# A change to a kernel

A Trainium2 kernel in raw Bass. Each change is traced through the code before it is run; then its result is given, and at the end why.

## The inputs

From the reference program:

~~~python
kernel_name = 'mk_flamingo_gated_d2_seqx_r8_715ac1'
~~~

The reference program's inputs, by name, type and shape:

~~~text
x: float32 [8, 128, 256]
ctx_2048: float32 [8, 128, 256]
g_xattn: float32 [2]
g_ffn: float32 [2]
L0_xattn_Wq: float32 [256, 256]
L0_xattn_bq: float32 [256]
L0_xattn_Wk: float32 [256, 256]
L0_xattn_bk: float32 [256]
L0_xattn_Wv: float32 [256, 256]
L0_xattn_bv: float32 [256]
L0_xattn_Wo: float32 [256, 256]
L0_xattn_bo: float32 [256]
L0_ffn_router_w: float32 [256, 8]
L0_ffn_gate_w: float32 [8, 256, 512]
L0_ffn_up_w: float32 [8, 256, 512]
L0_ffn_down_w: float32 [8, 512, 256]
L1_xattn_q_w: float32 [256, 256]
L1_xattn_q_b: float32 [256]
L1_xattn_k_w: float32 [256, 256]
L1_xattn_k_b: float32 [256]
L1_xattn_v_w: float32 [256, 256]
L1_xattn_v_b: float32 [256]
L1_xattn_k_img_w: float32 [256, 256]
L1_xattn_k_img_b: float32 [256]
L1_xattn_v_img_w: float32 [256, 256]
L1_xattn_v_img_b: float32 [256]
L1_xattn_o_w: float32 [256, 256]
L1_xattn_o_b: float32 [256]
L1_xattn_norm_q_w: float32 [256]
L1_xattn_norm_k_w: float32 [256]
L1_xattn_norm_k_img_w: float32 [256]
L1_ffn_ln1_w: float32 [256]
L1_ffn_ln2_w: float32 [256]
L1_ffn_wq: float32 [256, 2048]
L1_ffn_wk: float32 [256, 2048]
L1_ffn_wv: float32 [256, 2048]
L1_ffn_wo: float32 [2048, 256]
L1_ffn_gate_w: float32 [16, 256]
L1_ffn_eg_w: float32 [16, 176, 256]
L1_ffn_eu_w: float32 [16, 176, 256]
L1_ffn_ed_w: float32 [16, 256, 176]
L1_ffn_sg_w: float32 [352, 256]
L1_ffn_su_w: float32 [352, 256]
L1_ffn_sd_w: float32 [256, 352]
~~~

## The kernel

This version passes the check below. Parts that the changes do not touch are left out, as marked.

~~~python
from contextlib import ExitStack
import concourse.bass as bass
from concourse import mybir
F32 = mybir.dt.float32
F32R = mybir.dt.float32r
BF16 = mybir.dt.bfloat16
ALU = mybir.AluOpType
ACT = mybir.ActivationFunctionType
AX = mybir.AxisListType
B, S, D = 8, 128, 256
P = 128
T = B * S
C = D // P
XH, XD = 16, 16
AH, AD = 16, 128
E0, I0 = 8, 512
E1, I1, SI = 16, 176, 352
TOPK = 6
HALF = T // 2
# ... lines 20 to 26 stand in the diff
    def __init__(self, eng, sem):
        self.eng, self.sem, self.base, self.n = eng, sem, 0, 0
    def link(self, ins):
        self.n += 1
        ins.then_inc(self.sem, 1)
        self.eng.wait_ge(self.sem, self.base + self.n)
    def leave(self, start, steps, count):
        assert self.n == steps, (self.n, steps)
        self.base, self.n = start + count * steps, 0
def after(eng, sem, n):
    if isinstance(n, int) and n <= 0:
        return
    eng.wait_ge(sem, n)
def build(nc, ctx_d, x_d, wx_d, vec_d, gate_d, rw0_d, rw1_d, moe0_d, moe1_d, attn_d, out_d):
    stack = ExitStack()
    with stack:
        def sb(name, shape, dt=F32, where=None):
            return (where or stack).enter_context(nc.sbuf_tensor(name, shape, dt))
        def sem(name):
            return stack.enter_context(nc.semaphore(name))
        PS = stack.enter_context(nc.psum_tensor("PS", [P, 8, 512], F32))
        X = sb("X", [P, B, D])
        WX = [sb(f"WX{i}", [P, C, 4 * D]) for i in range(2)]
        head_rows = sb("head_rows", [P, HT])
        vecs = sb("vecs", [P, len(VEC), D])
        gates = sb("gates", [P, 4])
        tg = sb("tg", [P, 4])
        ident = sb("ident", [P, P])
        identb = sb("identb", [P, P], BF16)
# ... lines 56 to 65 stand in the diff
        rstd = sb("rstd", [P, B])
        mhalf = sb("mhalf", [P, B])
# ... lines 68 to 73 stand in the diff
        cT = [sb(f"cT{i}", [P, C, S], where=a) for i in range(2)]
        kvs = sb("kvs", [P, 2 * D], where=a)
# ... lines 76 to 81 left out
        probT = sb("probT", [P, XH, S], where=a)
        mx = sb("mx", [P, XH], where=a)
        rden = sb("rden", [P, XH], where=a)
        cx = sb("cx", [P, XH, XD], where=a)
# ... lines 86 to 94 stand in the diff
        wh = [sb(f"wh{i}", [P, 3 * D], F32R, f) for i in range(2)]
        wl = [sb(f"wl{i}", [P, 3 * D], F32R, f) for i in range(2)]
# ... lines 97 to 101 left out
        lg = sb("lg", [P, B, E1], where=f)
        pr = sb("pr", [P, B, E1], where=f)
        wk = sb("wk", [P, B, E1], where=f)
        cw = sb("cw", [P, B, E1 + 2], where=f)
        cr = sb("cr", [P, B, E1 + 2], where=f)
        top8 = sb("top8", [P, B, 8], where=f)
        red = sb("red", [P, B], where=f)
        cw3 = sb("cw3", [P, B, 3, 32], BF16, f)
        fxn = [sb(f"fxn{i}", [P, D], where=f) for i in range(2)]
# ... lines 111 to 126 left out
        rsum = sb("rsum", [P, B], where=g)
        causal = sb("causal", [P, S], where=g)
# ... lines 129 to 134 stand in the diff
        pool_turns, stats_done, rstd_done = sem("pool_turns"), sem("stats_done"), sem("rstd_done")
        dve_chain, pool_chain = sem("dve_chain"), sem("pool_chain")
        phase_end = sem("phase_end")
        class Xs:
            def __init__(s, n):
# ... lines 140 to 148 left out
                s.normed = sem(f"x{n}_normed")
# ... lines 150 to 154 left out
        class Fs:
            def __init__(s, n):
# ... lines 157 to 159 left out
                s.tlo = sem(f"f{n}_tlo")
                s.lg_done = sem(f"f{n}_lg_done")
                s.lg_out = sem(f"f{n}_lg_out")
                s.ex_done = sem(f"f{n}_ex_done")
# ... lines 164 to 166 left out
                s.w_in = sem(f"f{n}_w_in")
                s.w_in1 = sem(f"f{n}_w_in1")
                s.w_split = sem(f"f{n}_w_split")
                s.g_done = sem(f"f{n}_g_done")
                s.u_done = sem(f"f{n}_u_done")
                s.c_done = sem(f"f{n}_c_done")
                s.d_done = sem(f"f{n}_d_done")
                s.silu_done = sem(f"f{n}_silu_done")
# ... lines 175 to 178 left out
                s.acc_done = sem(f"f{n}_acc_done")
                s.y_out = sem(f"f{n}_y_out")
                s.yt_done = sem(f"f{n}_yt_done")
# ... lines 182 to 188 stand in the diff
            sem(k) for k in ("aw_split", "ring_done", "ring_act", "ring_dve", "ahi_done"))
        masked, aexp_done, norm_done, wo_done = (sem(k) for k in ("masked", "aexp_done", "norm_done", "wo_done"))
        ay_out, ayt_done, ay_free = (sem(k) for k in ("ay_out", "ayt_done", "ay_free"))
        block = stack.enter_context(nc.Block())
        def pool_wait(pool, sm_, n):
            after(pool, sm_, n)
            if not isinstance(n, int):
                pool.sem_inc(pool_turns, 1)
        def barrier(eng, k):
            eng.drain().then_inc(phase_end, 1)
            eng.wait_ge(phase_end, 5 * k)
# ... lines 200 to 217 left out
        def xattn_pe(pe, L):
# ... lines 219 to 239 left out
            def scores(par, j):
# ... lines 241 to 373 left out
        def ln_stats(dve, ch, src, use):
            for b in range(B):
                i = nc.vector.bn_stats(st[:, b, :], src[:, b, :])
            ch.link(i)
            for b in range(B):
                i = nc.vector.bn_aggr(mv[:, b, :], st[:, b, :])
            ch.link(i)
            nc.vector.tensor_scalar(ms[:, :].unsqueeze(2), mv[:, :, 1:2], LN_EPS, None, ALU.add).then_inc(stats_done, 1)
            dve.wait_ge(rstd_done, use)
        def ln_scale(out, src, b):
            return nc.vector.tensor_scalar(out, src, mv[:, b, 0:1], rstd[:, b:b + 1], ALU.subtract, ALU.mult)
        def power(pool, use):
            pool.wait_ge(stats_done, use)
            nc.gpsimd.tensor_tensor(rstd[:, :], ms[:, :], mhalf[:, :], ALU.pow).then_inc(rstd_done, 1)
# ... lines 388 to 460 left out
        def xattn_pool(pool, L):
            s = xs[L]
            def norm(b, part, src, ready):
                base = 6 * b + 3 * part
# ... lines 465 to 469 left out
                nc.gpsimd.tensor_tensor(src, src, vec(("nk1", "nq1")[part]), ALU.mult).then_inc(s.normed, 1)
                pool.sem_inc(s.pool_steps, 1)
# ... lines 472 to 490 left out
        def xattn_sp(sp, L):
# ... lines 492 to 505 stand in the diff
                after(pe, lo_done, b - 1)
                for c in range(C):
                    m = nc.tensor.transpose(PS[:, b % 2, c * P:(c + 1) * P], src[b % 2][:, c * P:(c + 1) * P], ident[:, :])
                m.then_inc(done, 1)
        def columns_act(act, done, hi_done):
            for b in range(B):
                act.wait_ge(done, b + 1)
                nc.scalar.activation(tT[:, :, b * S:(b + 1) * S], PS[:, b % 2, 0:D].rearrange("p (c s) -> p c s", c=C), ACT.Copy)
                nc.scalar.activation(tTh[:, :, b * S:(b + 1) * S], PS[:, b % 2, 0:D].rearrange("p (c s) -> p c s", c=C), ACT.Copy).then_inc(hi_done, 1)
        def columns_lo(dve, b, hi_done, lo_done):
            dve.wait_ge(hi_done, b + 1)
            split_lo(tTl[:, :, b * S:(b + 1) * S], PS[:, b % 2, 0:D].rearrange("p (c s) -> p c s", c=C), tTh[:, :, b * S:(b + 1) * S]).then_inc(lo_done, 1)
        def route_pe(pe, L):
# ... lines 519 to 522 left out
            for b in range(B):
                pe.wait_ge(s.tlo, b + 1)
                for c in range(C):
                    m = nc.tensor.matmul(PS[:, 2, b * E1:b * E1 + n], tT[:, c, b * S:(b + 1) * S], rw[:, c, lo_:hi_], start=(c == 0), stop=(c == C - 1))
            m.then_inc(s.lg_done, 1)
# ... lines 528 to 532 left out
        def route_act(act, L):
            s = fs[L]
            n = (E0, E1)[L]
            act.wait_ge(s.lg_out, 1)
            nc.scalar.activation(pr[:, :, 0:n], lg[:, :, 0:n], ACT.Exp, scale=(-1.0, 1.0)[L]).then_inc(s.ex_done, 1)
            act.wait_ge(s.ct_done, 1)
            nc.scalar.activation(cwT[:, :], PS[0:rows, 3, :].bitcast(BF16), ACT.Copy).then_inc(s.cwt_ready, 1)
        def route_dve(dve, L, ch):
# ... lines 541 to 544 left out
            def wide(x):
                return x.unsqueeze(2).broadcast_to([P, B, n])
# ... lines 547 to 581 stand in the diff
                if part == 2:
                    last.then_inc(s.cw_done, 1)
                    break
                ch.link(last)
                ch.link(v.tensor_tensor(cr[:, :, 0:full], src, cw3[:, :, part, 0:full], ALU.subtract))
                src = cr[:, :, 0:full]
        def loop_tiles(eng, J, body):
            body(0, 0, 0)
            body(1, 1, 0)
            pairs = (J - 2) // 2
# ... lines 592 to 602 left out
        def experts_pe(pe, L, J):
# ... lines 604 to 606 left out
            def down(u, half, par):
                pe.wait_ge(s.lo_done, u + 1)
                for c in range(C):
                    w0 = 2 * D + c * P
                    m = three(pe, acc(half, c), wh[par][:, w0:w0 + P], wl[par][:, w0:w0 + P], hhh[half][:, :], hhl[half][:, :], False, False, skip_group_check=True)
                m.then_inc(s.d_done, 1)
            def tile(j, par, cnt):
                pe.wait_ge(s.w_split, 3 * j + 3)
                for half in range(2):
                    u = 2 * j + half
                    t0 = half * HALF
                    for mat, bank, done, free in ((0, 0, s.g_done, s.silu_done), (1, 1, s.u_done, s.a_done)):
                        after(pe, free, u)
                        for c in range(C):
                            w0 = mat * D + c * P
# ... lines 622 to 633 left out
        def experts_act(act, L, J):
            s = fs[L]
            def tile(j, par, cnt):
                for half in range(2):
                    u = 2 * j + half
                    act.wait_ge(s.g_done, u + 1)
                    after(act, s.a_done, u - 1)
                    nc.scalar.activation(act_s[half][:, :], PS[:, 0, :], ACT.Silu).then_inc(s.silu_done, 1)
                    act.wait_ge(s.h_done, u + 1)
                    after(act, s.d_done, u - 1)
                    nc.scalar.activation(hhh[half][:, :], hh[half][:, :], ACT.Copy).then_inc(s.hi_done, 1)
            loop_tiles(act, J, tile)
        def experts_dve(dve, L, J):
            s = fs[L]
            def tile(j, par, cnt):
                for half in range(2):
                    u = 2 * j + half
                    dve.wait_ge(s.u_done, u + 1)
                    dve.wait_ge(s.silu_done, u + 1)
                    nc.vector.tensor_tensor(act_s[half][:, :], act_s[half][:, :], PS[:, 1, :], ALU.mult).then_inc(s.a_done, 1)
                    dve.wait_ge(s.a_done, u + 1)
                    dve.wait_ge(s.c_done, u + 1)
                    nc.vector.tensor_tensor(hh[half][:, :], act_s[half][:, :], PS[:, 2, :], ALU.mult).then_inc(s.h_done, 1)
                    dve.wait_ge(s.hi_done, u + 1)
                    split_lo(hhl[half][:, :], hh[half][:, :], hhh[half][:, :]).then_inc(s.lo_done, 1)
            loop_tiles(dve, J, tile)
        def experts_pool(pool, L, J, start=0):
            s = fs[L]
            def tile(j, par, cnt):
                pool_wait(pool, (s.w_in, s.w_in1)[par], 16 * cnt + 16)
                if not (isinstance(j, int) and j == 0):
                    pool_wait(pool, s.d_done, 2 * j - 2)
                nc.gpsimd.tensor_copy(wh[par][:, :], wraw[par][:, :]).then_inc(s.w_split, 1)
                nc.gpsimd.tensor_copy(selj[par][:, :], sel[:, bass.ds(j * P, P)]).then_inc(s.w_split, 1)
                pool_wait(pool, s.w_split, 3 * j + 2)
                nc.gpsimd.tensor_tensor(wl[par][:, :], wraw[par][:, :], wh[par][:, :].bitcast(F32), ALU.subtract).then_inc(s.w_split, 1)
            loop_tiles(pool, J, tile)
        def experts_sp(sp, L, J, w_d):
            s = fs[L]
            def tile(j, par, cnt):
                after(sp, s.w_split, 3 * j - 3)
                sp.dma_start(wraw[par][:, :], w_d[bass.ds(j, 1), :, :].rearrange("a p n -> (a p) n")).then_inc((s.w_in, s.w_in1)[par], 16)
            loop_tiles(sp, J, tile)
        def rows_pe(pe, acc_ready, done, free):
            pe.wait_ge(acc_ready, 4)
            for b in range(B):
                after(pe, free, b - 1)
                for c in range(C):
                    m = nc.tensor.transpose(PS[:, b % 2, c * P:(c + 1) * P], yT[:, c, b * S:(b + 1) * S], ident[:, :])
                m.then_inc(done, 1)
        def acc_act(act, acc_done, out):
            for half in range(2):
# ... lines 686 to 691 stand in the diff
                w, bank = which * D, PS[:, si % 4, :]
                for c in range(C):
                    m = three(pe, bank, ah[par][:, w + c * P:w + (c + 1) * P], al[par][:, w + c * P:w + (c + 1) * P],
                              tTh[:, c, half * HALF:(half + 1) * HALF], tTl[:, c, half * HALF:(half + 1) * HALF], c == 0, c == C - 1)
# ... lines 696 to 703 left out
            def pairs(lhs, rhs, half, si):
# ... lines 705 to 713 left out
            def wo(h, par):
                pe.wait_ge(aw_split, 4 * h + 4)
                for half in range(2):
                    for c in range(C):
                        w0 = 2 * D + c * P
# ... lines 719 to 813 left out
        def attn_dve(dve, ch):
# ... lines 815 to 822 left out
            def mask(h, half, r, si, d):
                dve.wait_ge(ring_done, r + 1)
                part = sm[:, 4 * half:4 * half + 4, :]
# ... lines 826 to 831 left out
            def norm(h, half):
                dve.wait_ge(aexp_done, 8 * h + 4 * half + 4)
                part = sm[:, 4 * half:4 * half + 4, :]
# ... lines 835 to 837 left out
            def head(h, par, last=False):
                r, si, n = PRE_RING + h * PER_RING, PRE_RING, 1 - par
                d = PRE_RD + PER_R * h
                step, vt = (1, 4) if last else (2, 10)
# ... lines 842 to 860 left out
        def attn_pool(pool):
            def split(h, par, dst, src, n, k):
                nc.gpsimd.tensor_copy(ah[par][:, dst:dst + n], araw[par][:, src:src + n]).then_inc(aw_split, 1)
                pool_wait(pool, aw_split, 4 * h + k + 1)
                nc.gpsimd.tensor_tensor(al[par][:, dst:dst + n], araw[par][:, src:src + n], ah[par][:, dst:dst + n].bitcast(F32), ALU.subtract).then_inc(aw_split, 1)
# ... lines 866 to 878 left out
        def attn_sp(sp):
            def load(par, src):
                sp.dma_start(araw[par][:, :], src).then_inc(aw_in[par], 16)
            load(0, attn_d[0])
            load(1, attn_d[1])
            with sp.Fori(1, AH // 2) as i:
                for par in range(2):
                    h = 2 * i + par
# ... lines 887 to 894 stand in the diff
            for L in range(2):
                sp.dma_start(WX[L][:, :, :], wx_d[L]).then_inc(wx_in, 16)
            sp.dma_start(vecs[:, :, :].rearrange("p a d -> p (a d)"), vec_d.partition_broadcast(P)).then_inc(vec_in, 16)
            sp.dma_start(gates[:, :], gate_d.partition_broadcast(P)).then_inc(vec_in, 16)
            sp.dma_start(rw[:, :, 0:E0], rw0_d).then_inc(vec_in, 16)
# ... lines 900 to 906 stand in the diff
            attn_sp(sp)
            barrier(sp, 4)
            experts_sp(sp, 1, J1, moe1_d)
            for b in range(B):
                sp.wait_ge(fs[1].tile_out, b + 1)
                sp.dma_start(out_d[b], X[:, b, :]).then_inc(out_done, 16)
            sp.wait_ge(out_done, 16 * B)
        @block.gpsimd
        def _(pool):
# ... lines 916 to 923 stand in the diff
            gp.affine_select(out=head_rows[:, :], in_=head_rows[:, :], compare_op=ALU.is_ge, fill=0.0, base=0,
                             pattern=[[-XD, HT]], channel_multiplier=1).then_inc(const_done, 1)
            pool.wait_ge(const_done, 3)
# ... lines 927 to 959 stand in the diff
            nc.scalar.activation(tg[:, :], gates[:, :], ACT.Tanh).then_inc(tg_done, 1)
# ... lines 961 to 970 stand in the diff
            columns_act(act, t_done, thi_done)
            attn_act(act)
            for half in range(2):
                for c in range(C):
                    act.wait_ge(wo_done, AH + 1)
                    nc.scalar.activation(ayT[:, c, half * HALF:(half + 1) * HALF], acc(half, c), ACT.Copy).then_inc(ay_out, 1)
            barrier(act, 4)
# ... lines 978 to 980 left out
            acc_act(act, fs[1].acc_done, fs[1].y_out)
        @block.tensor
        def _(pe):
# ... lines 984 to 993 stand in the diff
            columns_pe(pe, gxn, n_done, t_done, tlo_done)
            attn_pe(pe)
# ... lines 996 to 1001 left out
            barrier(pe, 4)
# ... lines 1003 to 1005 left out
            rows_pe(pe, fs[1].y_out, fs[1].yt_done, fs[1].y_free)
        @block.vector
        def _(dve):
# ... lines 1009 to 1015 stand in the diff
                ch.link(v.memset(rank8[:, e:e + 1], float(E0 - e)))
# ... lines 1017 to 1020 left out
            barrier(dve, 1)
            def normed(b, s_n, s_hi, s_lo, make):
                make(b)
                if b:
# ... lines 1025 to 1041 stand in the diff
            xattn_dve(dve, 1, ch)
            barrier(dve, 3)
            ln_stats(dve, ch, X, 4)
            for b in range(B):
                ch.link(ln_scale(Z[:, b, :], X[:, b, :], b))
            def row_scales(use, tmp):
                for b in range(B):
                    scale = mean_square(Z[:, b, :], tmp[:, :], ms[:, b:b + 1])
                    if b < B - 1:
                        ch.link(scale)
                scale.then_inc(stats_done, 1)
                dve.wait_ge(rstd_done, use)
            def scaled(out, b, weight):
                return v.scalar_tensor_tensor(out=out[b % 2][:, :], in0=Z[:, b, :], scalar=rstd[:, b:b + 1], in1=vec(weight), op0=ALU.mult, op1=ALU.mult)
            row_scales(5, gjunk)
            for b in range(B):
                after(dve, t_done, b - 1)
                normed(b, n_done, thi_done, tlo_done, lambda b: scaled(gxn, b, "ln1").then_inc(n_done, 1))
            dve.wait_ge(const_done, 6)
            attn_dve(dve, ch)
            for b in range(B):
                dve.wait_ge(ayt_done, b + 1)
                v.tensor_tensor(Z[:, b, :], PS[:, b % 2, 0:D], Z[:, b, :], ALU.add).then_inc(ay_free, 1)
            dve.wait_ge(ay_free, B)
            barrier(dve, 4)
            s = fs[1]
            row_scales(6, fjunk)
            for b in range(B):
                after(dve, s.t_done, b - 1)
                normed(b, s.n_done, s.thi, s.tlo, lambda b: scaled(fxn, b, "ln2").then_inc(s.n_done, 1))
            route_dve(dve, 1, ch)
            experts_dve(dve, 1, J1)
            for b in range(B):
                dve.wait_ge(s.yt_done, b + 1)
                v.tensor_tensor(Z[:, b, :], PS[:, b % 2, 0:D], Z[:, b, :], ALU.add).then_inc(s.y_free, 1)
                dve.wait_ge(s.y_free, b + 1)
                v.scalar_tensor_tensor(out=X[:, b, :], in0=Z[:, b, :], scalar=tg[:, 3:4], in1=X[:, b, :], op0=ALU.mult, op1=ALU.add).then_inc(s.tile_out, 1)
def kernel(**inputs):
# ... lines 1080 to 1083 left out
    def columns(m):
        return m.reshape(C, P, -1).transpose(1, 0, 2)
    def cross(k, v, q, o):
        return columns(np.concatenate([m.T for m in (k, v, q, o)], axis=1))
    def expert_tiles(gate, up, down, J):
        pad = ((0, J * P - gate.shape[0]), (0, 0))
# ... lines 1090 to 1097 stand in the diff
        "x": a["x"],
        "wx": np.stack([cross(*(a["L0_xattn_" + k] for k in ("Wk", "Wv", "Wq", "Wo"))),
                        cross(*(a["L1_xattn_" + k] for k in ("k_img_w", "v_img_w", "q_w", "o_w")))]),
        "vec": np.concatenate([a[k] for k in (
            "L0_xattn_bk", "L0_xattn_bv", "L0_xattn_bq", "L0_xattn_bo", "L1_xattn_k_img_b", "L1_xattn_v_img_b",
            "L1_xattn_q_b", "L1_xattn_o_b", "L1_xattn_norm_k_img_w", "L1_xattn_norm_q_w", "L1_ffn_ln1_w", "L1_ffn_ln2_w")]),
# ... lines 1104 to 1110 stand in the diff
        "attn": np.concatenate(heads + [a["L1_ffn_wo"].reshape(AH, P, D)], axis=2),
    }
    arrays = {k: np.ascontiguousarray(v) for k, v in arrays.items()}
# ... lines 1114 to 1118 left out
~~~

## The check

Each version is built for the chip and then run in the instruction-level simulator with its race detector on. The run must end, and the outputs must be finite and agree with the reference within bounds. A version can fail by a data race, a semaphore race, a deadlock, NaN or inf, wrong values, a read of memory that it has not written, or a refusal by the build. The simulator fills memory that was never written with NaN and refuses most reads of bytes that still belong to an earlier tile.

## Change 1, to the kernel above

~~~diff
--- before.py
+++ after.py
@@ -20,7 +20,8 @@
 NEG = -3.0e38
 LN_EPS, RMS_EPS = 1e-5, 1e-6
 HT = P // XD
-J0 = E0 * I0 // P
+SLOTS = T // P + E0 - 1
+EW = 2 * C * I0 + I0 // P * D
 J1 = -(-(E1 * I1 + SI) // P)
 VEC = ["bk0", "bv0", "bq0", "bo0", "bk1", "bv1", "bq1", "bo1", "nk1", "nq1", "ln1", "ln2"]
 class Chain:
@@ -56,10 +57,12 @@
         zeros = sb("zeros", [P, 512], F32R)
         rank8 = sb("rank8", [P, E0])
         rw = sb("rw", [P, C, E0 + E1])
-        tT = sb("tT", [P, C, T])
-        tTh = sb("tTh", [P, C, T], F32R)
-        tTl = sb("tTl", [P, C, T], F32R)
-        Z = sb("Z", [P, B, D])
+        sel = sb("sel", [3 * 32, J1 * P], BF16)
+        expert_ids = sb("expert_ids", [P, E0])
+        upto = sb("upto", [P, E0, E0])
+        earlier = sb("earlier", [P, P])
+        ones = sb("ones", [P, P])
+        tile_ids = sb("tile_ids", [P, SLOTS])
         st = sb("st", [P, B, 6])
         mv = sb("mv", [P, B, 2])
         ms = sb("ms", [P, B])
@@ -68,6 +71,8 @@
         kms = sb("kms", [P, 4])
         def vec(name):
             return vecs[:, VEC.index(name), :]
+        w0 = ExitStack()
+        WE = sb("WE", [P, E0, EW], where=w0)
         a = ExitStack()
         xn = sb("xn", [P, D], where=a)
         xT = sb("xT", [P, C, S], where=a)
@@ -86,9 +91,40 @@
         cxT = sb("cxT", [P, C, S], where=a)
         otmp = sb("otmp", [P, D], where=a)
         a.close()
+        e = ExitStack()
+        FX = sb("FX", [P, B, D], where=e)
+        rT = sb("rT", [P, C, T], where=e)
+        xs_s = [sb(f"xs_s{i}", [P, D], where=e) for i in range(2)]
+        xsT = [sb(f"xsT{i}", [P, C, P], where=e) for i in range(2)]
+        gs = [sb(f"gs{i}", [P, I0], where=e) for i in range(2)]
+        hs = sb("hs", [P, I0], where=e)
+        hT = sb("hT", [P, I0 // P, P], where=e)
+        y_s = [sb(f"y_s{i}", [P, D], where=e) for i in range(2)]
+        YG = sb("YG", [P, B, D], where=e)
+        route = sb("route", [P, B, E0], where=e)
+        rexp = sb("rexp", [P, B, E0], where=e)
+        hot = sb("hot", [P, B + 1, E0], where=e)
+        rmax = sb("rmax", [P, B], where=e)
+        rfirst = sb("rfirst", [P, B], where=e)
+        place = sb("place", [P, B + 1, E0], where=e)
+        more_than = sb("more_than", [P, E0, E0], where=e)
+        tiles_of = sb("tiles_of", [P, E0], where=e)
+        ends = sb("ends", [P, E0], where=e)
+        starts = sb("starts", [P, E0], where=e)
+        below = sb("below", [P, SLOTS, E0], where=e)
+        posf = sb("posf", [P, B], where=e)
+        pos = sb("pos", [P, B], mybir.dt.uint32, e)
+        exf = sb("exf", [P, SLOTS], where=e)
+        ex = sb("ex", [P, SLOTS], mybir.dt.int32, e)
+        e.close()
+        w0.close()
+        l1 = ExitStack()
+        tT = sb("tT", [P, C, T], where=l1)
+        tTh = sb("tTh", [P, C, T], F32R, l1)
+        tTl = sb("tTl", [P, C, T], F32R, l1)
+        Z = sb("Z", [P, B, D], where=l1)
         f = ExitStack()
         rows = 3 * 32
-        sel = sb("sel", [rows, J0 * P], BF16, f)
         selj = [sb(f"selj{i}", [rows, P], BF16, f) for i in range(2)]
         cwT = sb("cwT", [rows, T], BF16, f)
         wraw = [sb(f"wraw{i}", [P, 3 * D], where=f) for i in range(2)]
@@ -129,6 +165,9 @@
         gxn = [sb(f"gxn{i}", [P, D], where=g) for i in range(2)]
         gjunk = sb("gjunk", [P, D], where=g)
         g.close()
+        l1.close()
+        xs_d = nc.dram_tensor("xs_d", (SLOTS * P, D), F32).ap()
+        ys_d = nc.dram_tensor("ys_d", (SLOTS * P, D), F32).ap()
         x_in, vec_in, out_done = sem("x_in"), sem("vec_in"), sem("out_done")
         wx_in = sem("wx_in")
         const_done, tg_done = sem("const_done"), sem("tg_done")
@@ -182,7 +221,16 @@
                 s.y_free = sem(f"f{n}_y_free")
                 s.tile_out = sem(f"f{n}_tile_out")
         xs = [Xs(0), Xs(1)]
-        fs = [Fs(0), Fs(1)]
+        fs = [None, Fs(1)]
+        class Es:
+            n_done, t_done, t_free, lg_done, ex_done, hot_done, place_done, pos_done = (
+                sem("e_" + k) for k in ("n_done", "t_done", "t_free", "lg_done", "ex_done", "hot_done", "place_done", "pos_done"))
+            w_in, zero_in, scattered, gathered = (sem("e_" + k) for k in ("w_in", "zero_in", "scattered", "gathered"))
+            xs_in = [sem("e_xs_in0"), sem("e_xs_in1")]
+            y_out = [sem("e_y_out0"), sem("e_y_out1")]
+            xt_done, xt_ready, g_done, u_done, silu_done = (sem("e_" + k) for k in ("xt_done", "xt_ready", "g_done", "u_done", "silu_done"))
+            h_ready, ht_done, ht_ready, d_done, y_ready = (sem("e_" + k) for k in ("h_ready", "ht_done", "ht_ready", "d_done", "y_ready"))
+            lg_out, zeroed = sem("e_lg_out"), sem("e_zeroed")
         n_done, t_done, thi_done, tlo_done = (sem("n_" + k) for k in ("n_done", "t_done", "thi_done", "tlo_done"))
         aw_in = [sem("aw_in0"), sem("aw_in1")]
         aw_split, ring_done, ring_act, ring_dve, ahi_done = (
@@ -492,14 +540,24 @@
             s = xs[L]
             def load(par, src):
                 sp.dma_start(cT[par][:, :, :], src).then_inc(s.ctx_in[par], 16)
+            def expert_weights(e):
+                if L == 0:
+                    sp.dma_start(WE[:, e, :], moe0_d[e]).then_inc(Es.w_in, 16)
             load(0, ctx_d[0])
             load(1, ctx_d[1])
+            expert_weights(0)
+            expert_weights(1)
             for b, small_uses in ((2, 2), (3, 6), (4, 10)):
                 sp.wait_ge(s.small_done, small_uses)
                 load(b % 2, ctx_d[b])
+                expert_weights(b)
             for n in range(B - 5):
                 sp.wait_ge(s.small_done, PRE_SMALL + PER_SMALL * n + 4)
                 load((n + 5) % 2, ctx_d[n + 5])
+                expert_weights(n + 5)
+            if L == 0:
+                sp.wait_ge(Es.zeroed, 1)
+                sp.dma_start(xs_d.rearrange("(j p) n -> p j n", p=P), zeros[:, 0:D].bitcast(F32).unsqueeze(1).broadcast_to([P, SLOTS, D])).then_inc(Es.zero_in, 16)
         def columns_pe(pe, src, ready, done, lo_done):
             for b in range(B):
                 pe.wait_ge(ready, b + 1)
@@ -547,35 +605,23 @@
             dve.wait_ge(s.lg_done, 1)
             scores = PS[:, 2, 0:B * E1].rearrange("p (b e) -> p b e", e=E1)[:, :, 0:n]
             ch.link(v.memset(cw3[:, :, :, :], 0.0))
-            if L == 0:
-                v.tensor_copy(lg[:, :, 0:n], scores).then_inc(s.lg_out, 1)
-                dve.wait_ge(s.ex_done, 1)
-                ch.link(v.tensor_scalar(wk[:, :, 0:n], pr[:, :, 0:n], 1.0, None, ALU.add))
-                ch.link(v.reciprocal(pr[:, :, 0:n], wk[:, :, 0:n]))
-                ch.link(v.tensor_reduce(red[:, :], pr[:, :, 0:n], AX.X, ALU.max))
-                ch.link(v.tensor_tensor(wk[:, :, 0:n], pr[:, :, 0:n], wide(red[:, :]), ALU.is_equal))
-                ch.link(v.tensor_tensor(wk[:, :, 0:n], wk[:, :, 0:n], rank8[:, :].unsqueeze(1).broadcast_to([P, B, n]), ALU.mult))
-                ch.link(v.tensor_reduce(red[:, :], wk[:, :, 0:n], AX.X, ALU.max))
-                ch.link(v.tensor_tensor(wk[:, :, 0:n], wk[:, :, 0:n], wide(red[:, :]), ALU.is_equal))
-                ch.link(v.tensor_tensor(cw[:, :, 0:n], wk[:, :, 0:n], pr[:, :, 0:n], ALU.mult))
-            else:
-                ch.link(v.tensor_reduce(red[:, :], scores, AX.X, ALU.max))
-                v.tensor_tensor(lg[:, :, :], scores, wide(red[:, :]), ALU.subtract).then_inc(s.lg_out, 1)
-                dve.wait_ge(s.ex_done, 1)
-                ch.link(v.tensor_reduce(red[:, :], pr[:, :, :], AX.X, ALU.add))
-                ch.link(v.reciprocal(red[:, :], red[:, :]))
-                ch.link(v.tensor_tensor(pr[:, :, :], pr[:, :, :], wide(red[:, :]), ALU.mult))
-                for b in range(B):
-                    ch.link(v.max(top8[:, b, :], pr[:, b, :]))
-                ch.link(v.memset(top8[:, :, TOPK:8], -1.0))
-                for b in range(B):
-                    ch.link(v.match_replace(wk[:, b, :], top8[:, b, :], pr[:, b, :], -2.0))
-                ch.link(v.tensor_tensor(wk[:, :, :], wk[:, :, :], pr[:, :, :], ALU.not_equal))
-                ch.link(v.tensor_tensor(wk[:, :, :], wk[:, :, :], pr[:, :, :], ALU.mult))
-                ch.link(v.tensor_reduce(red[:, :], wk[:, :, :], AX.X, ALU.add))
-                ch.link(v.reciprocal(red[:, :], red[:, :]))
-                ch.link(v.memset(cw[:, :, E1:E1 + 2], 1.0))
-                ch.link(v.tensor_tensor(cw[:, :, 0:E1], wk[:, :, :], wide(red[:, :]), ALU.mult))
+            ch.link(v.tensor_reduce(red[:, :], scores, AX.X, ALU.max))
+            v.tensor_tensor(lg[:, :, :], scores, wide(red[:, :]), ALU.subtract).then_inc(s.lg_out, 1)
+            dve.wait_ge(s.ex_done, 1)
+            ch.link(v.tensor_reduce(red[:, :], pr[:, :, :], AX.X, ALU.add))
+            ch.link(v.reciprocal(red[:, :], red[:, :]))
+            ch.link(v.tensor_tensor(pr[:, :, :], pr[:, :, :], wide(red[:, :]), ALU.mult))
+            for b in range(B):
+                ch.link(v.max(top8[:, b, :], pr[:, b, :]))
+            ch.link(v.memset(top8[:, :, TOPK:8], -1.0))
+            for b in range(B):
+                ch.link(v.match_replace(wk[:, b, :], top8[:, b, :], pr[:, b, :], -2.0))
+            ch.link(v.tensor_tensor(wk[:, :, :], wk[:, :, :], pr[:, :, :], ALU.not_equal))
+            ch.link(v.tensor_tensor(wk[:, :, :], wk[:, :, :], pr[:, :, :], ALU.mult))
+            ch.link(v.tensor_reduce(red[:, :], wk[:, :, :], AX.X, ALU.add))
+            ch.link(v.reciprocal(red[:, :], red[:, :]))
+            ch.link(v.memset(cw[:, :, E1:E1 + 2], 1.0))
+            ch.link(v.tensor_tensor(cw[:, :, 0:E1], wk[:, :, :], wide(red[:, :]), ALU.mult))
             src = cw[:, :, 0:full]
             for part in range(3):
                 last = v.tensor_copy(cw3[:, :, part, 0:full], src)
@@ -686,6 +732,185 @@
                 for c in range(C):
                     act.wait_ge(acc_done, 1)
                     nc.scalar.activation(yT[:, c, half * HALF:(half + 1) * HALF], acc(half, c), ACT.Copy).then_inc(out, 1)
+        def slots(eng, body):
+            for j in range(3):
+                body(j, j % 2, (j - 3) // 2 if j % 2 else (j - 4) // 2)
+            pairs = (SLOTS - 5) // 2
+            with eng.Fori(0, pairs) as i:
+                body(2 * i + 3, 1, i)
+                body(2 * i + 4, 0, i)
+            for j in (SLOTS - 2, SLOTS - 1):
+                body(j, j % 2, pairs)
+        def is_last(j):
+            return isinstance(j, int) and j == SLOTS - 1
+        def is_first(j):
+            return isinstance(j, int) and j == 0
+        def tile_rows(d, j):
+            return d.rearrange("(j p) n -> j p n", p=P)[bass.ds(j, 1), :, :].rearrange("a p n -> (a p) n")
+        def ffn_pe(pe):
+            s = Es
+            for b in range(B):
+                pe.wait_ge(s.n_done, b + 1)
+                after(pe, s.t_free, b - 1)
+                for c in range(C):
+                    m = nc.tensor.transpose(PS[:, b % 2, c * P:(c + 1) * P], FX[:, b, c * P:(c + 1) * P], ident[:, :])
+                m.then_inc(s.t_done, 1)
+            for b in range(B):
+                pe.wait_ge(s.t_free, b + 1)
+                for c in range(C):
+                    m = nc.tensor.matmul(PS[:, 2, b * E0:(b + 1) * E0], rT[:, c, b * S:(b + 1) * S], rw[:, c, 0:E0], start=(c == 0), stop=(c == C - 1))
+            m.then_inc(s.lg_done, 1)
+            pe.wait_ge(s.hot_done, 1)
+            pl = PS[:, 3, 0:(B + 1) * E0].rearrange("p (b e) -> p b e", e=E0)
+            nc.tensor.matmul(pl, earlier[:, :], hot[:, :, :], start=True, stop=False, skip_group_check=True)
+            for b in range(B):
+                m = nc.tensor.matmul(pl[:, b + 1:B + 1, :], ones[:, :], hot[:, b, :].unsqueeze(1).broadcast_to([P, B - b, E0]),
+                                     start=False, stop=(b == B - 1), skip_group_check=True)
+            m.then_inc(s.place_done, 1)
+            def columns(par, loads):
+                pe.wait_ge(s.xs_in[par], 16 * loads)
+                for c in range(C):
+                    m = nc.tensor.transpose(PS[:, 5, c * P:(c + 1) * P], xs_s[par][:, c * P:(c + 1) * P], ident[:, :])
+                m.then_inc(s.xt_done, 1)
+            def up(e, par, mat, done):
+                w = WE[:, bass.ds(e, 1), mat * C * I0:(mat + 1) * C * I0].rearrange("p a (c n) -> p (a c) n", c=C)
+                for c in range(C):
+                    m = nc.tensor.matmul(PS[:, 2 * mat + par, :], xsT[par][:, c, :], w[:, c, :], start=(c == 0), stop=(c == C - 1))
+                m.then_inc(done, 1)
+            def turn_hidden(j):
+                pe.wait_ge(s.h_ready, j + 1)
+                for k in range(I0 // P):
+                    m = nc.tensor.transpose(PS[:, 4, k * P:(k + 1) * P], hs[:, k * P:(k + 1) * P], ident[:, :])
+                m.then_inc(s.ht_done, 1)
+            def down(j, par):
+                e = pe.value_load(ex[0:1, bass.ds(j, 1)], min_val=0, max_val=E0 - 1)
+                pe.wait_ge(s.ht_ready, j + 1)
+                w = WE[:, bass.ds(e, 1), 2 * C * I0:EW].rearrange("p a (k n) -> p (a k) n", n=D)
+                for k in range(I0 // P):
+                    m = nc.tensor.matmul(PS[:, 6 + par, 0:D], hT[:, k, :], w[:, k, :], start=(k == 0), stop=(k == I0 // P - 1))
+                m.then_inc(s.d_done, 1)
+            def tile(j, par, i):
+                e = pe.value_load(ex[0:1, bass.ds(j, 1)], min_val=0, max_val=E0 - 1)
+                pe.wait_ge(s.xt_ready, j + 1)
+                up(e, par, 0, s.g_done)
+                if not is_first(j):
+                    turn_hidden(j - 1)
+                if not is_last(j):
+                    columns(1 - par, i + 3)
+                up(e, par, 1, s.u_done)
+                if not is_first(j):
+                    down(j - 1, 1 - par)
+            pe.wait_ge(s.pos_done, 1)
+            pe.wait_ge(s.w_in, 16 * E0)
+            columns(0, 1)
+            slots(pe, tile)
+            turn_hidden(SLOTS - 1)
+            down(SLOTS - 1, (SLOTS - 1) % 2)
+        def ffn_act(act):
+            s = Es
+            for b in range(B):
+                act.wait_ge(s.t_done, b + 1)
+                nc.scalar.activation(rT[:, :, b * S:(b + 1) * S], PS[:, b % 2, 0:D].rearrange("p (c s) -> p c s", c=C), ACT.Copy).then_inc(s.t_free, 1)
+            act.wait_ge(s.lg_out, 1)
+            nc.scalar.activation(rexp[:, :, :], route[:, :, :], ACT.Exp, scale=-1.0).then_inc(s.ex_done, 1)
+            def columns(j, par):
+                act.wait_ge(s.xt_done, j + 1)
+                nc.scalar.activation(xsT[par][:, :, :].rearrange("p c s -> p (c s)"), PS[:, 5, 0:D], ACT.Copy).then_inc(s.xt_ready, 1)
+            def hidden_columns(j):
+                act.wait_ge(s.ht_done, j + 1)
+                nc.scalar.activation(hT[:, :, :].rearrange("p k s -> p (k s)"), PS[:, 4, :], ACT.Copy).then_inc(s.ht_ready, 1)
+            def tile(j, par, i):
+                act.wait_ge(s.g_done, j + 1)
+                nc.scalar.activation(gs[par][:, :], PS[:, par, :], ACT.Silu).then_inc(s.silu_done, 1)
+                if not is_first(j):
+                    hidden_columns(j - 1)
+                if not is_last(j):
+                    columns(j + 1, 1 - par)
+            columns(0, 0)
+            slots(act, tile)
+            hidden_columns(SLOTS - 1)
+        def ffn_dve(dve, ch):
+            s, v = Es, nc.vector
+            ln_stats(dve, ch, X, 2)
+            for b in range(B):
+                ln_scale(FX[:, b, :], X[:, b, :], b).then_inc(s.n_done, 1)
+            ch.link(v.memset(hot[:, B, :], 0.0))
+            dve.wait_ge(s.lg_done, 1)
+            v.tensor_copy(route[:, :, :].rearrange("p b e -> p (b e)"), PS[:, 2, 0:B * E0]).then_inc(s.lg_out, 1)
+            dve.wait_ge(s.ex_done, 1)
+            ch.link(v.tensor_scalar(rexp[:, :, :], rexp[:, :, :], 1.0, None, ALU.add))
+            ch.link(v.reciprocal(route[:, :, :], rexp[:, :, :]))
+            ch.link(v.tensor_reduce(rmax[:, :], route[:, :, :], AX.X, ALU.max))
+            ch.link(v.tensor_tensor(rexp[:, :, :], route[:, :, :], rmax[:, :].unsqueeze(2).broadcast_to([P, B, E0]), ALU.is_equal))
+            ch.link(v.tensor_tensor(rexp[:, :, :], rexp[:, :, :], rank8[:, :].unsqueeze(1).broadcast_to([P, B, E0]), ALU.mult))
+            ch.link(v.tensor_reduce(rfirst[:, :], rexp[:, :, :], AX.X, ALU.max))
+            v.tensor_tensor(hot[:, 0:B, :], rexp[:, :, :], rfirst[:, :].unsqueeze(2).broadcast_to([P, B, E0]), ALU.is_equal).then_inc(s.hot_done, 1)
+            ch.link(v.tensor_scalar(rmax[:, :], rmax[:, :], tg[:, 2:3], None, ALU.mult))
+            dve.wait_ge(s.place_done, 1)
+            ch.link(v.tensor_copy(place[:, :, :].rearrange("p b e -> p (b e)"), PS[:, 3, 0:(B + 1) * E0]))
+            ch.link(v.tensor_scalar(starts[:, :], place[:, B, :], 1.0 / P, None, ALU.mult))
+            ch.link(v.tensor_tensor(more_than[:, :, :], starts[:, :].unsqueeze(2).broadcast_to([P, E0, B]),
+                                    expert_ids[:, :].unsqueeze(1).broadcast_to([P, E0, B]), ALU.is_gt))
+            ch.link(v.tensor_reduce(tiles_of[:, :], more_than[:, :, :], AX.X, ALU.add))
+            ch.link(v.tensor_tensor(more_than[:, :, :], upto[:, :, :], tiles_of[:, :].unsqueeze(1).broadcast_to([P, E0, E0]), ALU.mult))
+            ch.link(v.tensor_reduce(ends[:, :], more_than[:, :, :], AX.X, ALU.add))
+            ch.link(v.tensor_tensor(starts[:, :], ends[:, :], tiles_of[:, :], ALU.subtract))
+            ch.link(v.tensor_scalar(starts[:, :], starts[:, :], float(P), None, ALU.mult))
+            ch.link(v.tensor_tensor(place[:, 0:B, :], place[:, 0:B, :], starts[:, :].unsqueeze(1).broadcast_to([P, B, E0]), ALU.add))
+            ch.link(v.tensor_tensor(place[:, 0:B, :], place[:, 0:B, :], hot[:, 0:B, :], ALU.mult))
+            ch.link(v.tensor_reduce(posf[:, :], place[:, 0:B, :], AX.X, ALU.add))
+            ch.link(v.tensor_copy(pos[:, :], posf[:, :]))
+            ch.link(v.tensor_tensor(below[:, :, :], ends[:, :].unsqueeze(1).broadcast_to([P, SLOTS, E0]),
+                                    tile_ids[:, :].unsqueeze(2).broadcast_to([P, SLOTS, E0]), ALU.is_le))
+            ch.link(v.tensor_reduce(exf[:, :], below[:, :, :], AX.X, ALU.add))
+            ch.link(v.tensor_scalar(exf[:, :], exf[:, :], float(E0 - 1), None, ALU.min))
+            v.tensor_copy(ex[:, :], exf[:, :]).then_inc(s.pos_done, 1)
+            def output_rows(j, par, stores):
+                dve.wait_ge(s.d_done, j + 1)
+                after(dve, s.y_out[par], 16 * stores)
+                v.tensor_copy(y_s[par][:, :], PS[:, 6 + par, 0:D]).then_inc(s.y_ready, 1)
+            def tile(j, par, i):
+                dve.wait_ge(s.u_done, j + 1)
+                dve.wait_ge(s.silu_done, j + 1)
+                v.tensor_tensor(hs[:, :], gs[par][:, :], PS[:, 2 + par, :], ALU.mult).then_inc(s.h_ready, 1)
+                if not is_first(j):
+                    output_rows(j - 1, 1 - par, i + 1)
+            slots(dve, tile)
+            output_rows(SLOTS - 1, (SLOTS - 1) % 2, (SLOTS - 1) // 2)
+            dve.wait_ge(s.gathered, 16 * B)
+            for b in range(B):
+                i = v.scalar_tensor_tensor(out=X[:, b, :], in0=YG[:, b, :], scalar=rmax[:, b:b + 1], in1=X[:, b, :], op0=ALU.mult, op1=ALU.add)
+            ch.link(i)
+        def ffn_pool(pool):
+            s = Es
+            power(pool, 2)
+            pool.wait_ge(s.n_done, B)
+            pool.wait_ge(s.zero_in, 16)
+            pool.wait_ge(s.pos_done, 1)
+            for b in range(B):
+                nc.gpsimd.indirect_dma_start(xs_d, bass.IndirectOffsetOnAxis(pos[:, b:b + 1], 0), FX[:, b, :], None).then_inc(s.scattered, 16)
+            for par in range(2):
+                pool.wait_ge(s.y_out[par], 16 * ((SLOTS + 1 - par) // 2))
+            for b in range(B):
+                nc.gpsimd.indirect_dma_start(YG[:, b, :], None, ys_d, bass.IndirectOffsetOnAxis(pos[:, b:b + 1], 0)).then_inc(s.gathered, 16)
+        def ffn_sp(sp):
+            s = Es
+            def load(j, par):
+                sp.dma_start(xs_s[par][:, :], tile_rows(xs_d, j)).then_inc(s.xs_in[par], 16)
+            def store(j, par):
+                sp.wait_ge(s.y_ready, j + 1)
+                sp.dma_start(tile_rows(ys_d, j), y_s[par][:, :]).then_inc(s.y_out[par], 16)
+            def tile(j, par, i):
+                if not (isinstance(j, int) and j + 2 >= SLOTS):
+                    sp.wait_ge(s.xt_done, j + 1)
+                    load(j + 2, par)
+                if not is_first(j):
+                    store(j - 1, 1 - par)
+            sp.wait_ge(s.scattered, 16 * B)
+            load(0, 0)
+            load(1, 1)
+            slots(sp, tile)
+            store(SLOTS - 1, (SLOTS - 1) % 2)
         PRE_RING, PER_RING, PRE_RA, PRE_RD, PER_R = 6, 12, 4, 2, 6
         def attn_pe(pe):
             def proj(h, par, which, half, si):
@@ -887,8 +1112,6 @@
                     sp.wait_ge(aw_split, 4 * h - 4)
                     sp.wait_ge(ring_done, PRE_RING + (h - 2) * PER_RING)
                     load(par, attn_d[bass.ds(h, 1), :, :].rearrange("a p n -> (a p) n"))
-        Js = (J0, J1)
-        Is = (I0, I1)
         @block.sync
         def _(sp):
             sp.dma_start(X[:, :, :], x_d.rearrange("b s d -> s b d")).then_inc(x_in, 16)
@@ -900,7 +1123,7 @@
             sp.dma_start(rw[:, :, E0:E0 + E1], rw1_d).then_inc(vec_in, 16)
             xattn_sp(sp, 0)
             barrier(sp, 1)
-            experts_sp(sp, 0, J0, moe0_d)
+            ffn_sp(sp)
             barrier(sp, 2)
             xattn_sp(sp, 1)
             barrier(sp, 3)
@@ -916,8 +1139,11 @@
             gp = nc.gpsimd
             gp.memset(ident[:, :], 0.0).then_inc(pool_chain, 1)
             gp.memset(identb[:, :], 0.0).then_inc(pool_chain, 1)
-            gp.memset(head_rows[:, :], 1.0).then_inc(pool_chain, 1)
-            pool.wait_ge(pool_chain, 3)
+            for m in (head_rows, earlier, ones):
+                gp.memset(m[:, :], 1.0).then_inc(pool_chain, 1)
+            pool.wait_ge(pool_chain, 5)
+            gp.affine_select(out=earlier[:, :], in_=earlier[:, :], compare_op=ALU.is_ge, fill=0.0, base=-1,
+                             pattern=[[1, P]], channel_multiplier=-1).then_inc(pool_chain, 1)
             for m in (ident, identb):
                 gp.affine_select(out=m[:, :], in_=m[:, :], compare_op=ALU.not_equal, fill=1.0, base=0,
                                  pattern=[[-1, P]], channel_multiplier=1).then_inc(const_done, 1)
@@ -927,33 +1153,30 @@
             gp.affine_select(out=head_rows[:, :], in_=head_rows[:, :], compare_op=ALU.is_ge, fill=0.0, base=XD - 1,
                              pattern=[[XD, HT]], channel_multiplier=-1).then_inc(const_done, 1)
             xattn_pool(pool, 0)
+            gp.memset(sel[:, :], 1.0).then_inc(pool_chain, 1)
+            pool.wait_ge(pool_chain, 7)
+            for step, (base, sign) in enumerate(((0, 1), (I1 - 1, -1))):
+                for part in range(3):
+                    v = sel[32 * part:32 * part + 32, :]
+                    i = gp.affine_select(out=v, in_=v, compare_op=ALU.is_ge, fill=0.0, base=base,
+                                         pattern=[[sign, J1 * P]], channel_multiplier=-sign * I1)
+                i.then_inc(pool_chain, 1)
+                pool.wait_ge(pool_chain, 8 + step)
             barrier(pool, 1)
-            for L in range(2):
-                power(pool, 2 + 4 * L)
-                n, I, J = (E0, E1 + 2)[L], Is[L], Js[L]
-                gp.memset(sel[:, :], 1.0).then_inc(pool_chain, 1)
-                k = 4 + L * 3
-                pool.wait_ge(pool_chain, k)
-                for step, (base, sign) in enumerate(((0, 1), (I - 1, -1))):
-                    for part in range(3):
-                        v = sel[32 * part:32 * part + 32, 0:J * P]
-                        i = gp.affine_select(out=v, in_=v, compare_op=ALU.is_ge, fill=0.0, base=base,
-                                             pattern=[[sign, J * P]], channel_multiplier=-sign * I)
-                    i.then_inc(pool_chain, 1)
-                    pool.wait_ge(pool_chain, k + step + 1)
-                experts_pool(pool, L, J)
-                if L == 0:
-                    barrier(pool, 2)
-                    xattn_pool(pool, 1)
-                    barrier(pool, 3)
-                    power(pool, 4)
-                    power(pool, 5)
-                    gp.memset(causal[:, :], 0.0).then_inc(const_done, 1)
-                    pool.wait_ge(const_done, 5)
-                    gp.affine_select(out=causal[:, :], in_=causal[:, :], compare_op=ALU.is_ge, fill=NEG, base=0,
-                                     pattern=[[-1, S]], channel_multiplier=1).then_inc(const_done, 1)
-                    attn_pool(pool)
-                    barrier(pool, 4)
+            ffn_pool(pool)
+            barrier(pool, 2)
+            xattn_pool(pool, 1)
+            barrier(pool, 3)
+            power(pool, 4)
+            power(pool, 5)
+            gp.memset(causal[:, :], 0.0).then_inc(const_done, 1)
+            pool.wait_ge(const_done, 6)
+            gp.affine_select(out=causal[:, :], in_=causal[:, :], compare_op=ALU.is_ge, fill=NEG, base=0,
+                             pattern=[[-1, S]], channel_multiplier=1).then_inc(const_done, 1)
+            attn_pool(pool)
+            barrier(pool, 4)
+            power(pool, 6)
+            experts_pool(pool, 1, J1)
         @block.scalar
         def _(act):
             act.wait_ge(vec_in, 64)
@@ -961,10 +1184,7 @@
             act.wait_ge(const_done, 4)
             xattn_act(act, 0)
             barrier(act, 1)
-            columns_act(act, fs[0].t_done, fs[0].thi)
-            route_act(act, 0)
-            experts_act(act, 0, J0)
-            acc_act(act, fs[0].acc_done, fs[0].y_out)
+            ffn_act(act)
             barrier(act, 2)
             xattn_act(act, 1)
             barrier(act, 3)
@@ -984,10 +1204,7 @@
             pe.wait_ge(const_done, 2)
             xattn_pe(pe, 0)
             barrier(pe, 1)
-            columns_pe(pe, fxn, fs[0].n_done, fs[0].t_done, fs[0].tlo)
-            route_pe(pe, 0)
-            experts_pe(pe, 0, J0)
-            rows_pe(pe, fs[0].y_out, fs[0].yt_done, fs[0].y_free)
+            ffn_pe(pe)
             barrier(pe, 2)
             xattn_pe(pe, 1)
             barrier(pe, 3)
@@ -1009,7 +1226,14 @@
             v = nc.vector
             ch = Chain(dve, dve_chain)
             ch.link(v.memset(zeros[:, :].bitcast(F32), 0.0))
+            dve.sem_inc(Es.zeroed, 1)
             ch.link(v.memset(mhalf[:, :], -0.5))
+            ch.link(v.memset(upto[:, :, :], 0.0))
+            for e in range(E0):
+                v.memset(expert_ids[:, e:e + 1], float(e))
+                v.memset(upto[:, e, 0:e + 1], 1.0)
+            for j in range(SLOTS):
+                v.memset(tile_ids[:, j:j + 1], float(j))
             for i in range(2):
                 ch.link(v.memset(v17[i][:, :, :], 1.0))
             for e in range(E0):
@@ -1025,17 +1249,7 @@
                     columns_lo(dve, b - 1, s_hi, s_lo)
                 if b == B - 1:
                     columns_lo(dve, b, s_hi, s_lo)
-            s = fs[0]
-            ln_stats(dve, ch, X, 2)
-            for b in range(B):
-                after(dve, s.t_done, b - 1)
-                normed(b, s.n_done, s.thi, s.tlo, lambda b: ln_scale(fxn[b % 2][:, :], X[:, b, :], b).then_inc(s.n_done, 1))
-            route_dve(dve, 0, ch)
-            experts_dve(dve, 0, J0)
-            for b in range(B):
-                dve.wait_ge(s.yt_done, b + 1)
-                v.scalar_tensor_tensor(out=X[:, b, :], in0=PS[:, b % 2, 0:D], scalar=tg[:, 2:3], in1=X[:, b, :], op0=ALU.mult, op1=ALU.add).then_inc(s.y_free, 1)
-            dve.wait_ge(s.y_free, B)
+            ffn_dve(dve, ch)
             barrier(dve, 2)
             for i in range(2):
                 ch.link(v.memset(v17[i][:, :, :], 1.0))
@@ -1057,7 +1271,7 @@
             for b in range(B):
                 after(dve, t_done, b - 1)
                 normed(b, n_done, thi_done, tlo_done, lambda b: scaled(gxn, b, "ln1").then_inc(n_done, 1))
-            dve.wait_ge(const_done, 6)
+            dve.wait_ge(const_done, 7)
             attn_dve(dve, ch)
             for b in range(B):
                 dve.wait_ge(ayt_done, b + 1)
@@ -1090,8 +1304,8 @@
         g, u, d = (np.pad(m, pad) for m in (gate, up, down))
         cols = [m.reshape(J, P, C, P).transpose(0, 3, 2, 1).reshape(J, P, D) for m in (g, u)]
         return np.concatenate(cols + [d.reshape(J, P, D)], axis=2)
-    def rows_of(w):
-        return w.transpose(0, 2, 1).reshape(-1, D)
+    def by_partition(w):
+        return w.reshape(E0, -1, P, w.shape[2]).transpose(0, 2, 1, 3).reshape(E0, P, -1)
     heads = [a["L1_ffn_" + k].reshape(C, P, AH, AD).transpose(2, 1, 0, 3).reshape(AH, P, D) for k in ("wq", "wk", "wv")]
     arrays = {
         "ctx": a["ctx_2048"].transpose(2, 0, 1).reshape(C, P, B, S).transpose(2, 1, 0, 3),
@@ -1104,7 +1318,7 @@
         "gate": np.concatenate([a["g_xattn"], a["g_ffn"]]),
         "rw0": columns(a["L0_ffn_router_w"]),
         "rw1": columns(a["L1_ffn_gate_w"].T),
-        "moe0": expert_tiles(rows_of(a["L0_ffn_gate_w"]), rows_of(a["L0_ffn_up_w"]), a["L0_ffn_down_w"].reshape(-1, D), J0),
+        "moe0": np.concatenate([by_partition(a["L0_ffn_" + k]) for k in ("gate_w", "up_w", "down_w")], axis=2),
         "moe1": expert_tiles(np.concatenate([a["L1_ffn_eg_w"].reshape(-1, D), a["L1_ffn_sg_w"]]),
                              np.concatenate([a["L1_ffn_eu_w"].reshape(-1, D), a["L1_ffn_su_w"]]),
                              np.concatenate([a["L1_ffn_ed_w"].transpose(0, 2, 1).reshape(-1, D), a["L1_ffn_sd_w"].T]), J1),
~~~

### Trace

1. The diff in order.
 - Constants: SLOTS = 1024/128 + 7 = 15, EW = 2·2·512 + 4·256 = 3072; J0 goes.
 - Allocations: persistent sel, expert_ids, upto, earlier, ones, tile_ids; scope w0 holds WE, with scopes a and e inside it; l1 holds tT, tTh, tTl, Z, with f and g inside it.
 - DRAM scratch xs_d, ys_d; class Es semaphores replace fs[0].
 - xattn_sp loads WE and zeroes xs_d; route_dve loses its L==0 arm.
 - New ffn_* routines for six queues; setup memsets, sel and counters of the Pool; waits const_done 6 and 7; host layout moe0.

2. Space. WE is 8·3072·4 = 98304 B per partition. Scope e: FX 8192, rT 8192, xs_s 2048, xsT 2048, gs 4096, hs 2048, hT 2048, y_s 2048, YG 8192, small tiles about 2.5 KiB: about 41 KiB. Persistent: X 8192, WX 2·8192, vecs 12288, head_rows 32, ident 512, identb 256, zeros 2048, sel J1·128·2. J1 = ceil((2816+352)/128) = 25, so sel is 6400. earlier and ones add 1024, rw 192. That is near 49 KiB; with w0 the sum is about 186 KiB with scope e and about 200 KiB with the larger scope a, below 208. l1 has 8+8+8+8 KiB, with f and g in it; several of their sizes are left out, but they fitted before with the same four tiles outside and persistent growth is small (sel moved from f at 8192). No refusal seen.

3. Overlap of w0 and l1. WE aliases tT, Z, the f tiles and most of the g tiles. Layer 0 ends at barrier 2, xattn 1 uses scope a, which lies after WE in w0; then barrier 3; then Z is written. Does xattn_sp(1) write WE? `if L == 0` blocks it. Are WE loads in xattn 0 over scope a? WE is allocated before a and a sits above it. Does l1 use begin before barrier 3? The memset of v17 is not in the shown l1 list and stays where it was. Closed by `barrier(dve, 3)`.

4. Scope e over scope a. FX is written after barrier 1, and hot too. YG is written by gathers after barrier 1; the vector engine waits `s.gathered, 16 * B` before barrier 2. Scope a bytes are reused by xattn 1 after barrier 2. Stores from y_s: Pool waits both y_out totals before the gathers. Closed. The cT loads all precede barrier 1 in the SP queue, consumed by xattn engines.

5. SP's zero-fill. `sp.wait_ge(Es.zeroed, 1)`, raised by `dve.sem_inc(Es.zeroed, 1)` after ch.link(memset zeros), whose wait is on the same queue. So the data landed. The source is [128, 15, 256] broadcast; the destination p j n. Shapes agree. zeros is F32R, bitcast to F32: no cast. Pool waits zero_in 16 before scatter: ordered. One DMA, so 16 is full.
 Is WE load w_in shared across 8 DMAs? PE waits 128 = all. Closed.

6. Constants. Pool: memset pool_chain 1..5, wait 5, then affine_select earlier raises 6; identity selects raise const_done. `pool.wait_ge(pool_chain, 7)` after sel memset: 6 and 7 both needed. Then steps 8, 9. Each step's three selects on distinct 32-partition ranges increment only at the last one. Does the final count cover the other two? Same shape as in the former code; the Pool queue is FIFO, cores 0-1 handle part 0 and so on; step 2's part 0 reads what step 1's part 0 wrote in the same core. Completion in order of the queue is as the Trainium skill's GPSIMD page gives only per core: core k finishes its share in order, and the last instruction completes when all eight signal. So the increment implies all earlier shares. Fine.
 const_done: 2 identities + the two head_rows selects = 4; `pool.wait_ge(const_done, 3)` for the first head_rows. act waits 4. causal memset makes 5, and select 6 under the old numbering.

7. New waits say 6 and 7. The old code had `pool.wait_ge(const_done, 5)` after the causal memset, and dve wait 6. Now it waits 6 after one added increment, and dve 7. Who supplies the extra increment? The hunk's printed increments: identities loop 2, head_rows 2, causal 1, causal select 1 = 6. The lines between are hidden? Context in the second Pool hunk starts at 927; lines 924 to 926 are shown in the kernel: affine_select head_rows `.then_inc(const_done, 1)` at 917..., `pool.wait_ge(const_done, 3)`. 8. So the Pool's constants are fully visible: the two selects of ident and identb, the two of head_rows, then the causal memset. Count at the Pool's wait: 2 + 2 + 1 = 5, against `pool.wait_ge(const_done, 6)`. The select on `earlier` raises `pool_chain` instead. Could an unseen line, say in xattn_pool or the vector setup, supply a sixth? Then the earlier kernel's `wait_ge(const_done, 5)` would be met before its own causal memset was done, and its `dve.wait_ge(const_done, 6)` before the causal select, a race that the passing version cannot hold. Apart from the moved causal memset and its select, none of the added lines raises const_done. The only remaining increment is the causal select itself, queued behind the wait. The Pool stops there for ever.

9. Does something fail earlier, in layer 0? Parities: at j=0, i=-2, `columns(1, 1)`; at j=3, i=0, `columns(0, 3)` for tile 4, the third even load; at j=13, i=5, `columns(0, 8)` for tile 14, the eighth. y_s: j=3 writes tile 2 after `16 * 1` stores; j=13 writes tile 12 after 6; the last tile waits 7. All match.

10. PSUM banks. Gate bank par at tile j: PE waits `xt_ready, j + 1`, which the scalar queue raises after Silu of j-2. Up bank 2+par: `h_ready` for j-1, already waited, follows the product of j-2. Bank 4: `ht_ready` was waited in down(j-2) before turn_hidden(j-1). Bank 5: xt_ready j+1 precedes columns(j+1). Bank 6+par: h_ready of j follows output_rows(j-2) in the vector queue. No collision.

11. SBUF in the loop. hs: the product at j waits u_done j+1, after turn_hidden(j-1) on PE. hT: ht_done j+1 follows down(j-1). xsT and xs_s: xt_done covers both readers. `ex` is read after `pos_done`.

12. Routing. earlier[p,i] is 1 where i > p, so the first matmul gives counts among earlier rows; the ones matmuls add blocks below b, and column B gets the total. more_than compares total/128 with 0..7, giving the ceiling; ends and starts follow. At most 15 tiles are occupied, so positions stay inside 1920 rows. Scatter waits the zero-fill; loads wait `scattered, 16 * B`, and gathers wait 8 and 7 stores. expert_ids memsets carry no increment, but the barrier drain precedes use.

13. Weighing: layer 0 appears ordered and right. At the start of layer 1's attention the Pool waits for 6 with 5 available, certain on every schedule; the vector engine's wait for 7 cannot be met either, nor barrier 4. The forecast is a hang.

Verdict before the run: it deadlocks (chance of passing: 4 in 100).

### Result

The version deadlocked.

~~~text
DeadlockException: Deadlock detected!
simulate(): machine quiescent with 52 timeline(s) still parked — deadlock:
  core 0 I-1303: parked on SemWait { wait: SyncWait { sync_type: semaphore, id: 206, ant_name: Some("ring_done"), wait_mode: sem_ge_imm, wait_value: Some(1), wait_reg: None }, receive_overhead_ns: 8 }
  core 0 I-3364: parked on SemWait { wait: SyncWait { sync_type: semaphore, id: 205, ant_name: Some("aw_split"), wait_mode: sem_ge_imm, wait_value: Some(2), wait_reg: None }, receive_overhead_ns: 29 }
[cut]
~~~

## Trying a fix

Step 8 found this fault. The message, cut after two entries, shows waits for `ring_done` 1 and `aw_split` 2 parked: attention starved behind the Pool's `pool.wait_ge(const_done, 6)`. The repair restores 5 there, and 6 in `dve.wait_ge(const_done, 7)`, which has the same slip.

~~~diff
--- before.py
+++ after.py
@@ -1171,5 +1171,5 @@
             power(pool, 5)
             gp.memset(causal[:, :], 0.0).then_inc(const_done, 1)
-            pool.wait_ge(const_done, 6)
+            pool.wait_ge(const_done, 5)
             gp.affine_select(out=causal[:, :], in_=causal[:, :], compare_op=ALU.is_ge, fill=NEG, base=0,
                              pattern=[[-1, S]], channel_multiplier=1).then_inc(const_done, 1)
@@ -1272,5 +1272,5 @@
                 after(dve, t_done, b - 1)
                 normed(b, n_done, thi_done, tlo_done, lambda b: scaled(gxn, b, "ln1").then_inc(n_done, 1))
-            dve.wait_ge(const_done, 7)
+            dve.wait_ge(const_done, 6)
             attn_dve(dve, ch)
             for b in range(B):
~~~

The causal memset supplies the fifth increment and its select the sixth, so both waits can be met and still order memset, select and use. Layer 0 already ran to its end under the race detector, since the parked waits belong to layer 1's attention. What remains is unseen so far: the moved `sel`, the tiles of `l1`, the last expert phase and the output values. Those counts look unchanged, so a pass is likely. Chance of passing: 91 in 100.

The patched version passed the check.

The pass confirms that both waits can be met and still order memset, select and use; on a chip the patched version was not run. It cures the fault and gives up neither an overlap nor a part of the change. No run tested either hunk alone, though the arithmetic needs both. That the later counts "look unchanged" rested partly on left-out lines of attention and the experts; the pass bears it out for the check. The words "unseen so far" reach too far: the fill of `sel` precedes barrier 1, and `Z` and the `tT` tiles are written ahead of layer 1's attention, so only their later uses had not run.

## Why change 1 failed

An absolute wait may ask for no more than the increments that can land without passing it. The rule comes from the code's own arithmetic. Before the change each of the two waits equalled the increments that the Pool queues up to what it guards, and the new select, which raises `pool_chain`, left those totals alone. A chip would hang too (not run): the Trainium skill's page "Debugging Trainium Hangs" lists unsatisfiable semaphore waits as a cause.

The trace in hindsight. The forecast was right, and step 8, printed inside the paragraph of step 7, decided it: "5, against `pool.wait_ge(const_done, 6)`".

Step 1 is false at "six queues": the new routines are five, `ffn_pe`, `ffn_act`, `ffn_dve`, `ffn_pool` and `ffn_sp`. Step 2's "near 49 KiB" is somewhat high: the persistent tiles it lists sum to 47,328 bytes, about 46.2 KiB, before small tiles; the small tiles of scope e sum to 2,168 bytes, about 2.1 KiB and not 2.5; the room remains. Step 7's "at 917" is a wrong line number: the first `head_rows` select starts at line 924. Step 6's "cores 0-1 handle part 0 and so on" is false for operands that start at partition 32 or 64, since the cores are counted from the operand's start. The `pool_chain` waits after each group still order the two groups.

Step 3 on `v17` and step 2 on f and g rested partly on left-out lines. The patched version changes only the two waits and no allocation, so its pass settles those doubts for the check.

To carry over. When a change adds a setup instruction and raises later absolute waits, recount every increment of that semaphore: confirm which semaphore the new instruction raises, and that the count is reachable before the wait.
